# A change to a kernel

A Trainium2 kernel in raw Bass. Each change is traced through the code before it is run; then its result is given, and at the end why.

## The inputs

The reference program's inputs, by name, type and shape:

~~~text
x: float32 [2, 512, 128]
ctx_1024: float32 [2, 77, 128]
L0_xattn_in_proj_w: float32 [384, 128]
L0_xattn_in_proj_b: float32 [384]
L0_xattn_out_w: float32 [128, 128]
L0_xattn_out_b: float32 [128]
L0_xattn_score_w: float32 [1, 128]
L0_xattn_score_b: float32 [1]
L1_xattn_WQ1: float32 [128, 128]
L1_xattn_WK1: float32 [128, 128]
L1_xattn_WV1: float32 [128, 128]
L1_xattn_WQ2: float32 [128, 128]
L1_xattn_WK2: float32 [128, 128]
L1_xattn_WV2: float32 [128, 128]
L1_xattn_W_ff1: float32 [128, 512]
L1_xattn_b_ff1: float32 [512]
L1_xattn_W_ff2: float32 [512, 128]
L1_xattn_b_ff2: float32 [128]
L1_xattn_g1: float32 [128]
L1_xattn_be1: float32 [128]
L1_xattn_g2: float32 [128]
L1_xattn_be2: float32 [128]
L1_xattn_g3: float32 [128]
L1_xattn_be3: float32 [128]
L2_xattn_ln1_g: float32 [128]
L2_xattn_ln1_b: float32 [128]
L2_xattn_sa_wq: float32 [128, 128]
L2_xattn_sa_bq: float32 [128]
L2_xattn_sa_wk: float32 [128, 128]
L2_xattn_sa_bk: float32 [128]
L2_xattn_sa_wv: float32 [128, 128]
L2_xattn_sa_bv: float32 [128]
L2_xattn_sa_wo: float32 [128, 128]
L2_xattn_sa_bo: float32 [128]
L2_xattn_ln2_g: float32 [128]
L2_xattn_ln2_b: float32 [128]
L2_xattn_ca_wq: float32 [128, 128]
L2_xattn_ca_bq: float32 [128]
L2_xattn_ca_wk: float32 [128, 128]
L2_xattn_ca_bk: float32 [128]
L2_xattn_ca_wv: float32 [128, 128]
L2_xattn_ca_bv: float32 [128]
L2_xattn_ca_wo: float32 [128, 128]
L2_xattn_ca_bo: float32 [128]
L2_xattn_ln3_g: float32 [128]
L2_xattn_ln3_b: float32 [128]
L2_xattn_fc1_w: float32 [128, 512]
L2_xattn_fc1_b: float32 [512]
L2_xattn_fc2_w: float32 [512, 128]
L2_xattn_fc2_b: float32 [128]
L3_xattn_ln1_g: float32 [128]
L3_xattn_ln1_b: float32 [128]
L3_xattn_ln2_g: float32 [128]
L3_xattn_ln2_b: float32 [128]
L3_xattn_ln3_g: float32 [128]
L3_xattn_ln3_b: float32 [128]
L3_xattn_a1_wq: float32 [128, 128]
L3_xattn_a1_wk: float32 [128, 128]
L3_xattn_a1_wv: float32 [128, 128]
L3_xattn_a1_wo: float32 [128, 128]
L3_xattn_a1_bo: float32 [128]
L3_xattn_a2_wq: float32 [128, 128]
L3_xattn_a2_wk: float32 [128, 128]
L3_xattn_a2_wv: float32 [128, 128]
L3_xattn_a2_wo: float32 [128, 128]
L3_xattn_a2_bo: float32 [128]
L3_xattn_ff_w1: float32 [128, 1024]
L3_xattn_ff_b1: float32 [1024]
L3_xattn_ff_w2: float32 [512, 128]
L3_xattn_ff_b2: float32 [128]
L3_xattn_d_q1: float32 [1]
L3_xattn_d_k1: float32 [1]
L3_xattn_d_v1: float32 [1]
L3_xattn_d_w1: float32 [1]
L3_xattn_d_q2: float32 [1]
L3_xattn_d_k2: float32 [1]
L3_xattn_d_v2: float32 [1]
L3_xattn_d_w2: float32 [1]
~~~

## The kernel

This version passes the check below. Parts that the changes do not touch are left out, as marked.

~~~python
from contextlib import ExitStack
import numpy as np
import concourse.bass as bass
from concourse import mybir
F32 = mybir.dt.float32
BF16 = mybir.dt.bfloat16
F16 = mybir.dt.float16
I16 = mybir.dt.int16
ALU = mybir.AluOpType
ACT = mybir.ActivationFunctionType
AX = mybir.AxisListType.X
P = 128
D = 128
B, N, M = 2, 512, 77
H = 16
DH = D // H
QB = N // P
T = B * QB
NT = B * N
# ... lines 20 to 46 left out
BIAS = {"L1.ff": "L1_xattn_b_ff2", "L2.ca0": "L2_xattn_sa_bo", "L2.co": "L2_xattn_ca_bo", "L2.ff": "L2_xattn_fc2_b",
        "L3.ca0": "L3_xattn_a1_bo", "L3.co": "L3_xattn_a2_bo", "L3.ff": "L3_xattn_ff_b2"}
# ... lines 49 to 51 left out
SQUARE = ["L1_xattn_WK2", "L1_xattn_WV2", "L2_xattn_ca_wk", "L2_xattn_ca_wv", "L3_xattn_a2_wk", "L3_xattn_a2_wv",
# ... lines 53 to 56 left out
          "L3_xattn_a2_wq", "L3_xattn_a2_wo"]
SQUARE_LOAD = 6
BANDS = 4
V = H // BANDS
# ... lines 61 to 68 left out
PAIRS = 2 * B * V * QB
PROJECTED_AT, ADDED_AT, RSTD_AT, TURNED_AT, QUERIES_AT, CROSS_AT = 40, 40, 44, 48, 50, PAIRS + 2
HIDDEN = (2, 3, 6, 7)
PV_BEHIND = 2
FIRST_STATE_AT, FIRST_PROJECTED_AT, FIRST_TURNED_AT, FIRST_QUERIES_AT, FIRST_SWAPPED_AT = 19, 20, 24, 27, 28
MAX_SLOT = (1, 2, 0, 1, 2, 0, 1, 2) + (2, 0, 0, 1, 2, 0, 1, 2)
SCORE_SLOT = (2, 0, 1, 2, 0, 1, 1, 2) + (2, 0, 1, 2, 0, 1, 2, 0)
HIDDEN_1, OUTPUTS_1 = (2, 3, 4, 5), 6
HIDDEN_2, OUTPUTS_2 = (2, 3, 0, 1), 4
# ... lines 78 to 84 stand in the diff
        m = 0
        while m < M:
            block, p = divmod(h * M + m, P)
            n = min(M - m, P - p)
            yield h, m, n, block, p
            m += n
def rope_tables():
# ... lines 92 to 94 left out
    return np.stack([np.tile(np.concatenate([c, c]), (H, 1)), np.tile(np.concatenate([-s, s]), (H, 1))])
def build(nc, ins, out, stop=99):
    ctx = ExitStack()
    with ctx:
        def sb(name, shape, dt=F32):
            return ctx.enter_context(nc.sbuf_tensor(name, shape, dt))
        sems = {}
        families = {
            "one": (["L1.sa", "L1.ca"], dict(s=T, exp=T, t=T, pt=T, o=T, m=T, x=T)),
            "heads": (["L2.sa", "L2.ca"], dict(sc=0, max=4 * T, maxT=B * V, qs=B * V, s=8 * T, e=8 * T,
# ... lines 105 to 111 stand in the diff
            "norm": (["L2.ln1", "L2.ln2", "L2.ln3", "L3.ln1", "L3.ln2", "L3.ln3"], dict(xh=B)),
        }
        shared = {}
        for family, (stages, signals) in families.items():
            for signal, n in signals.items():
                for i, stage in enumerate(stages):
                    shared[f"{stage}.{signal}"] = (f"{family}.{signal}", i * n)
        def count(stage, signal):
            return shared.get(f"{stage}.{signal}", ("", 0))[1]
        def S(name):
            name = shared.get(name, (name, 0))[0]
            if name not in sems:
                sems[name] = ctx.enter_context(nc.semaphore(name.replace(".", "_")))
            return sems[name]
# ... lines 126 to 137 left out
        W = {n: wsq[:, i, :] for i, n in enumerate(SQUARE)}
# ... lines 139 to 142 left out
        ident, ident16 = sb("ident", [P, P]), sb("ident16", [P, P], BF16)
# ... lines 144 to 147 left out
        head_mask = sb("head_mask", [P, H])
# ... lines 149 to 158 left out
        xh = sb("xh", [P, T, D])
# ... lines 160 to 169 left out
        kc = sb("kc", [P, 4, B * M])
# ... lines 171 to 173 left out
        k12 = sb("k12", [P, B, V, M])
        vc2 = sb("vc2", [M, B, H, VW])
        km3 = sb("km3", [P, B, H, M], BF16)
        stats = sb("stats", [P, 8, 16])
        q_stack = sb("q_stack", [P, U * N], BF16)
        k_stack = sb("k_stack", [P, U * N], BF16)
# ... lines 180 to 185 stand in the diff
        l0_best = sb("l0_best", [B, 8])
        l0_next = sb("l0_next", [B, 8])
        onehot = sb("onehot", [P, B, QB, TOPK])
        onehotT = gel[0:TOPK, :, :].rearrange("r b (t n) -> r b t n", n=P)
        kept = sb("kept", [P, T])
        l0_xs = sb("l0_xs", [P, B * TOPK])
        l0_q = sb("l0_q", [P, B * TOPK])
        l0_qblk = e_buf[:, 1, 0:B * H * TOPK].rearrange("p (b n) -> p b n", b=B)
        l0_p = e_buf[0:80, 1, 512:512 + 4 * M].rearrange("p (n m) -> p n m", m=M)
        l0_st = sb("l0_st", [80, 3, 4])
        l0_pt = e_buf[0:M, 1, 1024:1024 + B * H * TOPK]
        l0_od = e_buf[:, 1, 1536:1536 + B * H * TOPK].rearrange("p (b h q) -> p b h q", b=B, h=H)
        l0_ot = sb("l0_ot", [P, B, TOPK])
        l0_ao = sb("l0_ao", [TOPK, B, D])
        q_int, k_int = q_stack[:, 0:NT], q_stack[:, NT:2 * NT]
        k_band = q_stack[:, 2 * NT:6 * NT].rearrange("p (v n) -> p v n", v=V)
        v_band = q_stack[:, 6 * NT:10 * NT].rearrange("p (t b h c) -> p t b h c", b=B, h=H, c=BAND)
# ... lines 203 to 205 left out
        flat_e = [qk[:, 0:FLAT]]
        flat_e += [e_buf[:, :, :].rearrange("p a n -> p (a n)")[:, i * FLAT:(i + 1) * FLAT] for i in range(2)]
# ... lines 208 to 221 left out
        ps = ctx.enter_context(nc.psum_tensor("ps", [P, 8, 512], F32))
        ps_flat = ps[:, :, :].rearrange("p b c -> p (b c)")
        def tile(a, i):
            return a[:, i * P:(i + 1) * P]
# ... lines 226 to 263 left out
        def _(sp):
# ... lines 265 to 290 left out
            if stop >= 3:
                for n in range(PAIRS):
                    done, value = turned(n)
                    sp.wait_ge(S("ints.rounded"), 2 * (n + 1))
# ... lines 295 to 298 left out
                for i in range(T):
                    done, value = turned(PAIRS + i)
                    sp.wait_ge(S("cross.rounded"), i + 1)
                    if i >= len(flat_turned):
                        sp.wait_ge(S("cross.keys"), i - len(flat_turned) + 1)
# ... lines 304 to 310 left out
        def _(pool):
# ... lines 312 to 314 left out
            pool.memset(ident[:, :], 0.0).then_inc(S("const.base"), 1)
            pool.memset(ident16[:, :], 0.0).then_inc(S("const.base"), 1)
# ... lines 317 to 325 left out
            select(ident[:, :], [[-1, P]], 0, 1, 1.0, ALU.not_equal).then_inc(S("const.made"), 1)
            select(ident16[:, :], [[-1, P]], 0, 1, 1.0, ALU.not_equal).then_inc(S("const.made"), 1)
            select(hide_q[:, :], [[-1, P]], 0, 1, MASKED, ALU.is_ge).then_inc(S("const.made"), 1)
            select(head_mask[:, :], [[-DH, H]], 0, 1, 0.0, ALU.is_ge).then_inc(S("const.made"), 1)
            pool.wait_ge(S("const.made"), 4)
            select(head_mask[:, :], [[DH, H]], DH - 1, -1, 0.0, ALU.is_ge).then_inc(S("const.made"), 1)
# ... lines 332 to 346 left out
            for v in range(V):
                pool.tensor_scalar(km2[:, :, v, :], kc2, band_mask[:, v:v + 1], 0.0, ALU.mult, ALU.add
                                   ).then_inc(S("ctx.masked"), 1)
                pool.tensor_scalar(k12[:, :, v, :], kc2, band_mask[:, v:v + 1], band_one[:, v:v + 1],
                                   ALU.mult, ALU.add).then_inc(S("ctx.masked"), 1)
# ... lines 352 to 355 left out
            def rstds_of(name, k):
                r = rstd[:, k * QB:(k + 1) * QB]
                pool.wait_ge(S("ln.mv"), ln_turn(name, k))
                pool.tensor_scalar(r, mv[:, k * QB:(k + 1) * QB, 1], EPS, None, ALU.add).then_inc(S("ln.ve"), 1)
                pool.wait_ge(S("ln.ve"), ln_turn(name, k))
                pool.tensor_tensor(r, r, minus_half[:, :], ALU.pow).then_inc(S("ln.rstd"), 1)
            def post_norm(name, be, k):
                pool.wait_ge(S(f"{name}.scaled"), count(name, "scaled") + k + 1)
# ... lines 364 to 366 left out
            def add_bias(name, free, k, halves):
                pool.wait_ge(S(free), count(*free.rsplit(".", 1)) + halves)
                bias = spread[:, SPREAD.index(BIAS[name]), :].unsqueeze(1).broadcast_to([P, QB, D])
                pool.tensor_tensor(half_rows(x, k), half_rows(x, k), bias, ALU.add).then_inc(S("add.biased"), 1)
# ... lines 371 to 373 left out
            def masked(b):
                pool.wait_ge(S("L2.sa.rope"), 2 * b + 2)
                for v in range(V):
                    pool.tensor_scalar(half(km[:, v, :], b), half(kT, b), band_mask[:, v:v + 1], 0.0, ALU.mult, ALU.add
                                       ).then_inc(S("L2.sa.keys"), 1)
# ... lines 379 to 427 left out
            def shift_pairs():
                def shift(n):
                    c = 2 * (n % 8)
                    pool.wait_ge(S("ints.nm"), n + 1)
                    pool.tensor_scalar(stats[:, 1, c:c + 2], stats[:, 0, c:c + 2], sders[:, 8:9], None, ALU.mult
                                       ).then_inc(S("ints.m"), 1)
                def rounded(n):
                    pool.wait_ge(S("ints.recip"), n // 2 + 1)
                    if n >= TURNING:
                        pool.wait_ge(*turned(n - TURNING))
                    for j in range(2):
                        c = 2 * (n % 8) + j
                        pool.tensor_scalar(t_rows[n % TURNING][:, j, :], e_ring[n % len(e_ring)][:, j, :],
                                          stats[:, 2, c:c + 1], 0.0, ALU.mult, ALU.add).then_inc(S("ints.rounded"), 1)
                for n in range(PAIRS + ROUND_BEHIND):
                    if n < PAIRS:
                        shift(n)
                    if n >= ROUND_BEHIND:
                        rounded(n - ROUND_BEHIND)
                    if n == RSTD_AT:
                        rstds_of("L3.ln2", 0)
            def flat_scaled():
                for i in range(T):
                    if i == 1:
                        rstds_of("L3.ln2", 1)
                    if i == 5:
                        for h in range(B):
                            add_bias("L3.co", "L3.ln2.xh", h, B)
                    e = flat_e[i % len(flat_e)].rearrange("p (h m) -> p h m", m=M)
                    pool.wait_ge(S("cross.recip"), i + 1)
                    pool.tensor_tensor(e, e, cr_rec[:, i % 4, :].unsqueeze(2).broadcast_to([P, H, M]), ALU.mult
                                       ).then_inc(S("cross.scaled"), 1)
            if stop >= 2:
                diagonals()
                rstds_of("L2.ln2", 1)
                add_bias("L2.co", "L2.ln2.xh", 1, B)
# ... lines 464 to 469 stand in the diff
            if stop >= 3:
                for h in range(B):
                    rstds_of("L3.ln1", h)
                    add_bias("L3.ca0", "L3.ln1.xh", h, h + 1)
                shift_pairs()
                flat_scaled()
                for h in range(B):
                    rstds_of("L3.ln3", h)
                for h in range(B):
                    add_bias("L3.ff", "L3.ln3.xh", h, B)
        @block.tensor
        def _(pe):
            def turn_half(src, ready, k, each=1, bank=None):
                bank = k if bank is None else bank
                pe.wait_ge(S(ready), count(*ready.rsplit(".", 1)) + each * (k + 1))
                for t in range(QB):
                    mm = pe.transpose(ps[:, bank, t * P:(t + 1) * P], src[:, k * QB + t, :], ident[:, :])
                mm.then_inc(S("state.turned"), 1)
            def turn_state(src, ready, each=1):
                for k in range(B):
                    turn_half(src, ready, k, each)
# ... lines 491 to 500 left out
            def single_head():
                def width(i):
                    return (i % QB + 1) * P if i < T else M
                def scores(i):
                    if i >= 2:
                        pe.wait_ge(S("one.exp"), i - 1)
                    b, n = i % T // QB, width(i)
                    keys = kT[:, b * N:b * N + n] if i < T else kc[:, 1, b * M:(b + 1) * M]
# ... lines 509 to 512 left out
                def turn(i):
                    pe.wait_ge(S("one.exp"), i + 1)
# ... lines 515 to 532 left out
                def queries(k):
                    pe.wait_ge(S("state.T"), state("L1.ca", k))
                    project("L1.ca", W["L1_xattn_WQ2"], k, k).then_inc(S("L1.ca.q.mm"), 1)
# ... lines 536 to 575 left out
            def out_rows(name, w2, k, bank=4):
# ... lines 577 to 581 left out
                mm.then_inc(S("add.o"), 1)
# ... lines 583 to 606 left out
            def project_half(name, wo, k, bank):
                pe.wait_ge(S("state.T"), state(name, k))
                for t in range(QB):
                    o = ps[:, bank, t * P:(t + 1) * P]
                    mm = pe.matmul(o, tile(xT, k * QB + t), wo, start=True, stop=True)
                mm.then_inc(S(f"{name}.o"), 1)
            def causal_maxima():
                for g in range(B * V):
                    b, v = divmod(g, V)
                    pe.wait_ge(S("L2.sa.keys"), g + 1)
# ... lines 617 to 647 left out
            def second_queries(k):
                pe.wait_ge(S("state.T"), state("L2.ca", k))
                project("L2.ca", W["L2_xattn_ca_wq"], k, 7).then_inc(S("L2.ca.q.mm"), 1)
# ... lines 651 to 653 left out
            def self_heads(between):
# ... lines 655 to 669 left out
                def outputs(m):
# ... lines 671 to 681 left out
                    mm.then_inc(S("heads.pv"), 1)
                last = B * V * QB
                for m in range(last + PV_BEHIND):
                    if m < last:
                        scores(m)
                    if m >= PV_BEHIND:
                        outputs(m - PV_BEHIND)
                        g = (m - PV_BEHIND) // QB - 1
                        if (m - PV_BEHIND) % QB == 0 and g >= 0:
                            if g >= 1:
                                pe.wait_ge(S("heads.out"), count("L2.sa", "out") + g)
                            if g == V:
                                pe.wait_ge(S("add.x"), count("L2.ca0", "x") + 1)
# ... lines 695 to 715 left out
            def cross_heads():
# ... lines 717 to 738 left out
                def outputs(g):
# ... lines 740 to 747 left out
                    mm.then_inc(S("heads.pv"), 1)
# ... lines 749 to 763 left out
                def rest():
# ... lines 765 to 837 left out
                    pe.wait_ge(S("add.x"), count("L2.co", "x") + 1)
# ... lines 839 to 845 left out
                    turn_half(xh, "L2.ln3.xh", 0, bank=7)
# ... lines 847 to 852 left out
                    after("out", V + 3)
                    turn(7)
                def second_outputs():
                    turn_half(xh, "L2.ca.out", 1, V, bank=7)
                    project_half("L2.co", W["L2_xattn_ca_wo"], 1, 6)
                return first_maxima, rest, last_turn, second_outputs
# ... lines 859 to 869 stand in the diff
                    for c in range(FLAT_BLOCKS):
                        mm = pe.matmul(ps[:, 6 + b, t * P:(t + 1) * P], v_flat[:, b, c, :],
                                       tile(flat_keys[i % len(flat_keys)], c), start=(c == 0),
                                       stop=(c == FLAT_BLOCKS - 1))
                    mm.then_inc(S("cross.pv"), 1)
# ... lines 875 to 897 stand in the diff
            pe.wait_ge(S("const.made"), 7)
            pe.wait_ge(S("x.loaded"), 16)
            for k in range(B):
                for t in range(QB):
                    mm = pe.transpose(ps[:, k, t * P:(t + 1) * P], x[:, k * QB + t, :], ident[:, :])
                mm.then_inc(S("L0.turned"), 1)
            pe.wait_ge(S("cols.loaded"), 16)
            pe.transpose(ps[:, 2, 0:NCOL], col_rows[:, :], ident[0:NCOL, 0:NCOL]).then_inc(S("cols.turned"), 1)
# ... lines 906 to 909 left out
            for b in range(B):
                mm = pe.transpose(ps[:, 2, 128 + b * M:128 + (b + 1) * M], ctx_rows[:, b, :], ident[0:M, 0:M])
            mm.then_inc(S("cols.turned"), 1)
            pe.wait_ge(S("inproj.loaded"), 32)
            for k in range(4):
                mm = pe.transpose(ps[:, 3, k * P:(k + 1) * P], in_proj[:, k, :], ident[:, :])
# ... lines 916 to 925 left out
            ctx_w = [(wT[:, 1, :], wT[:, 2, :], "L0_bv"), (W["L1_xattn_WK2"], W["L1_xattn_WV2"], None),
                     (W["L2_xattn_ca_wk"], W["L2_xattn_ca_wv"], "L2_xattn_ca_bv"),
                     (W["L3_xattn_a2_wk"], W["L3_xattn_a2_wv"], None)]
# ... lines 929 to 938 left out
            pe.matmul(ps[:, 1, 0:B * M], swap[:, :], kc[:, 2, :], start=True, stop=True).then_inc(S("ctx.swapped"), 1)
# ... lines 940 to 1009 left out
            if stop >= 2:
# ... lines 1011 to 1024 left out
                first_maxima, rest, last_turn, second_outputs = cross_heads()
# ... lines 1026 to 1036 left out
            if stop >= 3:
                for k in range(B):
                    turn_half(xh, "L3.ln1.xh", k)
                    qkv("L3.sa", W["L3_xattn_a1_wq"], W["L3_xattn_a1_wk"], W["L3_xattn_a1_wv"], k)
                def int_scores(n):
# ... lines 1042 to 1046 left out
                    if n >= 3:
                        pe.wait_ge(S("ints.exp"), 2 * (n - 2))
                    for j in (2 * pair, 2 * pair + 1):
                        r = slice(BAND * j, BAND * (j + 1))
                        mm = pe.matmul(ps[:, 2 * (n % 3) + j % 2, :], tile(q_int, b * QB + qb)[r, :],
                                       k_band[r, v, b * N:(b + 1) * N], start=True, stop=True)
                    mm.then_inc(S("ints.s"), 1)
                def int_outputs(n):
# ... lines 1055 to 1063 left out
                            pe.matmul(ps[BAND * band:BAND * (band + 1), 7, :], no_weight[:, :], half(k_int, b),
                                      start=True, stop=False)
                    for kb in range(QB):
                        for j in range(2):
                            band = 2 * pair + j
                            c = (j * QB + kb) * P
                            mm = pe.matmul(ps[BAND * band:BAND * (band + 1), 7, qb * P:(qb + 1) * P],
# ... lines 1071 to 1077 stand in the diff
                    if n >= VALUES_BEHIND:
                        int_outputs(n - VALUES_BEHIND)
                    if n == PROJECTED_AT:
                        project_half("L3.ca0", W["L3_xattn_a1_wo"], 0, 6)
                    if n == TURNED_AT:
                        turn_half(xh, "L3.ln2.xh", 0, bank=6)
                    if n == QUERIES_AT:
# ... lines 1085 to 1090 stand in the diff
                project_half("L3.co", W["L3_xattn_a2_wo"], 1, 5)
                gated_feed_forward("L3.ff", l3_w1, l3_w2)
        @block.scalar
        def _(act):
            def copy(o, i, sem):
                act.activation(o, i, ACT.Copy).then_inc(S(sem), 1)
            def state_out(name, g=None, b=None, halves=range(B), bank=None):
                for k in halves:
                    act.wait_ge(S("state.turned"), turnings(name, k))
                    turned_at = k if bank is None else bank
                    if g is None:
                        copy(half(xT, k), ps[:, turned_at, :], "state.T")
                    else:
                        act.activation(half(xT, k), ps[:, turned_at, :], ACT.Identity, scale=g, bias=b
                                       ).then_inc(S("state.T"), 1)
            def project_out(dst, mm, bank, sem, bias=None, halves=range(B)):
                for k in halves:
                    act.wait_ge(S(mm), k + 1)
                    if bias is None:
                        copy(half(dst, k), ps[:, bank + k, :], sem)
                    else:
                        act.activation(half(dst, k), ps[:, bank + k, :], ACT.Identity, bias=bias).then_inc(S(sem), 1)
            def single_head():
                def width(i):
                    return (i % QB + 1) * P if i < T else M
                def exps(i):
                    act.wait_ge(S("one.m"), i + 1)
                    if i >= 2:
                        act.wait_ge(S("one.t"), i - 1)
                    at = i % T
                    act.activation(e_buf[:, i % 2, 0:width(i)], ps[:, 2 + i % 2, 0:width(i)], ACT.Exp,
                                   bias=stats[:, 1, at:at + 1], scale=ONE_SCALE, accum_out=stats[:, 2, at:at + 1]
                                   ).then_inc(S("one.exp"), 1)
# ... lines 1124 to 1163 left out
            def self_exps():
                for n in range(2 * B * V * QB):
# ... lines 1166 to 1168 left out
                    if n >= len(e_ring):
                        act.wait_ge(S("heads.pv"), count("L2.sa", "pv") + (n - len(e_ring)) // 2 + 1)
                    act.activation(e_ring[n % len(e_ring)][:, :, 0:N - kb * P],
                                   ps[:, 2 * (n % 3):2 * (n % 3) + 2, 0:N - kb * P], ACT.Exp
# ... lines 1173 to 1179 left out
            def cross_exps():
                state_out("L2.ca0", halves=[1], bank=7)
                for n in range(2 * B * V):
                    act.wait_ge(S("heads.s"), count("L2.ca", "s") + n + 1)
                    if n < len(e_ring):
                        act.wait_ge(S("heads.pv"), count("L2.sa", "pv") + 4 * T)
                    else:
                        act.wait_ge(S("heads.pv"), count("L2.ca", "pv") + (n - len(e_ring)) // 2 + 1)
                    act.activation(e_ring[n % len(e_ring)][0:M, :, :],
                                   ps[0:M, 2 * SCORE_SLOT[n]:2 * SCORE_SLOT[n] + 2, :], ACT.Exp
# ... lines 1190 to 1194 left out
                    if n == 2 * V - 1:
                        state_out("L2.co", halves=[0], bank=7)
                third_state(0)
            def cross():
                def rounded(i):
                    act.wait_ge(S("cross.scaled"), i + 1)
                    if i >= len(flat_rows):
# ... lines 1202 to 1220 stand in the diff
                act.activation(half(xT, b), ps[:, 6 + b, :], ACT.Identity, scale=sders[:, 11:12]).then_inc(S("state.T"), 1)
            def outputs_out(b):
                act.wait_ge(S("ints.pv"), PAIRS // B * (b + 1))
                act.activation(half(xT, b), ps[:, 7, :], ACT.Identity, scale=sders[:, 10:11]).then_inc(S("state.T"), 1)
            for k in range(B):
                act.wait_ge(S("L0.turned"), k + 1)
                copy(half(xT, k), ps[:, k, :], "L0.xT")
            act.wait_ge(S("wT.turned"), 1)
            copy(wT[:, :, :].rearrange("p t d -> p (t d)"), ps[:, 3, :], "wT.made")
            act.wait_ge(S("cols.made"), 1)
            for layer, bias in enumerate((col("L0_xattn_in_proj_b", 1), None, col("L2_xattn_ca_bk"), None)):
                act.wait_ge(S("ctx.mm"), layer + 1)
                src = ps[:, (5, 6, 7, 0)[layer], 0:B * M]
                if bias is None:
                    copy(kc[:, layer, :], src, "ctx.k")
                else:
                    act.activation(kc[:, layer, :], src, ACT.Identity, bias=bias).then_inc(S("ctx.k"), 1)
            act.wait_ge(S("L0.picked"), 1)
            copy(l0_xs[:, :], ps[:, 3, 0:B * TOPK], "L0.picked.sb")
            act.wait_ge(S("L0.sub"), 1)
            act.activation(l0_p, l0_p, ACT.Exp, scale=HEAD_SCALE).then_inc(S("L0.exp"), 1)
            act.wait_ge(S("L0.t"), 1)
            copy(l0_pt, ps[0:M, 3, 0:B * 160], "L0.pt")
            act.wait_ge(S("L0.ao.mm"), 1)
            copy(l0_ao[:, :, :].rearrange("p b d -> p (b d)"), ps[0:TOPK, 7, 0:B * D], "L0.ao")
# ... lines 1246 to 1252 left out
            if stop >= 2:
# ... lines 1254 to 1268 left out
                act.wait_ge(S("heads.pv"), count("L2.ca", "pv") + B * V)
# ... lines 1270 to 1274 left out
            if stop >= 3:
                state_out("L3.sa", col("L3_xattn_ln1_g"), col("L3_xattn_ln1_b"))
                for n in range(PAIRS):
                    act.wait_ge(S("ints.m"), n + 1)
                    if n >= len(e_ring):
                        act.wait_ge(S("ints.rounded"), 2 * (n - len(e_ring) + 1))
                    for j in range(2):
                        c = 2 * (n % 8) + j
                        act.activation(e_ring[n % len(e_ring)][:, j, :], ps[:, 2 * (n % 3) + j, :], ACT.Exp,
                                       bias=stats[:, 1, c:c + 1], scale=sders[:, 8:9],
                                       accum_out=stats[:, 3, c:c + 1]).then_inc(S("ints.exp"), 1)
# ... lines 1286 to 1301 left out
        def _(dve):
            own = [0]
            def then(ins):
                own[0] += 1
                ins.then_inc(S("dve.own"), 1)
                dve.wait_ge(S("dve.own"), own[0])
# ... lines 1308 to 1315 left out
            def normal(name, k, to=None):
# ... lines 1317 to 1320 left out
                ins.then_inc(S(f"{name}.xh"), 1)
                if to is not None:
                    dve.wait_ge(S(f"{name}.xh"), count(name, "xh") + k + 1)
                    dve.tensor_tensor(half_rows(x, k), half_rows(xh, k),
                                      spread[:, to, :].unsqueeze(1).broadcast_to([P, QB, D]), ALU.mult
                                      ).then_inc(S(f"{name}.scaled"), 1)
# ... lines 1327 to 1331 left out
            def stats_of(ready, k, tiles):
                dve.wait_ge(S(ready), count(*ready.rsplit(".", 1)) + k + 1)
                for t in tiles:
                    ins = dve.bn_stats(st[:, k * QB + t, :], x[:, k * QB + t, :])
                then(ins)
            def means_of(k):
                for t in range(k * QB, (k + 1) * QB):
                    ins = dve.bn_aggr(mv[:, t, :], st[:, t, :])
                ins.then_inc(S("ln.mv"), 1)
            def cross_queries(k, bank):
                dve.wait_ge(S("L3.ca.q.mm"), k + 1)
                quantise(half(q_int, k), ps[:, bank, :], half(ta, k), sders[:, DQ2:DQ2 + 1]).then_inc(S("L3.ca.q"), 1)
            def add_to_x(name, bank, halves=range(B)):
                for k in halves:
                    dve.wait_ge(S(f"{name}.o"), count(name, "o") + k + 1)
                    dve.wait_ge(S(f"{name}.biased"), count(name, "biased") + k + 1)
                    dve.tensor_tensor(half_rows(x, k), bank_rows(bank + k), half_rows(x, k), ALU.add
                                      ).then_inc(S(f"{name}.x"), 1)
            def single_head():
                def width(i):
                    return (i % QB + 1) * P if i < T else M
                def maxima(i):
                    at = i % T
                    dve.wait_ge(S("one.s"), i + 1)
                    then(dve.tensor_reduce(stats[:, 0, at:at + 1], ps[:, 2 + i % 2, 0:width(i)], AX, ALU.max,
                                           negate=True))
                    dve.tensor_scalar(stats[:, 1, at:at + 1], stats[:, 0, at:at + 1], ONE_SCALE, None, ALU.mult
                                      ).then_inc(S("one.m"), 1)
                def added(i):
# ... lines 1361 to 1365 left out
                    dve.wait_ge(S("one.exp"), i + 1)
                    then(dve.reciprocal(stats[:, 3, at:at + 1], stats[:, 2, at:at + 1]))
                    dve.wait_ge(S("one.o"), i + 1)
                    dve.scalar_tensor_tensor(x[:, at, :], ps[:, 6 + i % 2, 0:P], stats[:, 3, at:at + 1], x[:, at, :],
                                             ALU.mult, ALU.add).then_inc(S("one.x"), 1)
# ... lines 1371 to 1404 left out
            def rotate(dst, raw, swapped, scale, sem, turn):
# ... lines 1406 to 1408 left out
                dve.tensor_tensor(half(dst[0], dst[1]), a, b, ALU.add).then_inc(S(sem), 1)
# ... lines 1410 to 1415 left out
            def head_shift(name, g, bank):
                b, v = divmod(g, V)
                dve.wait_ge(S("heads.maxT"), count(name, "maxT") + g + 1)
                dve.scalar_tensor_tensor(q_shift[:, b, v, :], half(qT, b), band_mask[:, v:v + 1], ps[:, bank, :],
                                         ALU.mult, ALU.add).then_inc(S("heads.qs"), 1)
            def head_copied(name, g, blocks):
                dve.wait_ge(S("heads.pv"), count(name, "pv") + blocks * (g + 1))
# ... lines 1423 to 1449 left out
            def cross_heads():
                def maxima(i):
# ... lines 1452 to 1457 left out
                    dve.tensor_reduce(nm, s, AX, ALU.max, negate=True).then_inc(S("heads.max"), 1)
# ... lines 1459 to 1500 left out
                add_to_x("L2.co", 7, [0])
                moments("L2.ln3", 0, "L2.co.x", 1)
# ... lines 1503 to 1511 left out
                add_to_x("L2.co", 5, [1])
                moments("L2.ln3", 1, "L2.co.x", 1)
                normal("L2.ln3", 1)
            def cross():
                def by_head(a):
                    return a.rearrange("p (h m) -> p h m", m=M)
                def banks_of(i):
                    return [by_head(ps[:, 3 * (i % 2) + g, 0:n * M]) for g, (_, n) in enumerate(CROSS_GROUPS)]
                def maxima(i):
# ... lines 1521 to 1536 stand in the diff
                    then(dve.tensor_tensor(cr_sum[:, i % 4, :], cr_sum[:, i % 4, :], sc(DW2).broadcast_to([P, H]), ALU.mult))
                    dve.reciprocal(cr_rec[:, i % 4, :], cr_sum[:, i % 4, :]).then_inc(S("cross.recip"), 1)
                def keys(i):
                    dve.wait_ge(*turned(PAIRS + i))
                    if i >= len(flat_keys):
                        dve.wait_ge(S("cross.pv"), i - len(flat_keys) + 1)
                    dve.tensor_scalar(flat_keys[i % len(flat_keys)], flat_turned[i % len(flat_turned)], QMAX, None,
                                      ALU.min).then_inc(S("cross.keys"), 1)
                def rest():
                    for i in range(2, T + FLAT_KEYS_BEHIND):
# ... lines 1547 to 1570 stand in the diff
            for v in range(V):
                ins = dve.tensor_reduce(band_one[:, v:v + 1],
                                        ident[:, :].rearrange("p (j c) -> p j c", c=BAND)[:, :, spare_row(v)],
                                        AX, ALU.add)
            ins.then_inc(S("bands.made"), 1)
            dve.memset(z3[:, :], 0.0)
            then(dve.memset(l0_zero, 0.0))
            dve.wait_ge(S("cols.turned"), 3)
            dve.tensor_copy(cols[:, :], ps[:, 2, 0:NCOL]).then_inc(S("cols.made"), 1)
            then(dve.tensor_copy(scalars[:, :], ps[:, 2, 64:73]))
# ... lines 1581 to 1584 left out
            dve.reciprocal(sders[:, 0:8], scalars[:, 0:8])
            for k in range(2):
                dve.scalar_tensor_tensor(sders[:, 8 + k:9 + k], sc(4 * k), HEAD_SCALE, sc(4 * k + 1),
                                         ALU.mult, ALU.mult)
                ins = dve.tensor_tensor(sders[:, 10 + k:11 + k], sc(4 * k + 2), sc(4 * k + 3), ALU.mult)
            then(ins)
            dve.wait_ge(S("L0.scores"), 1)
            then(dve.tensor_scalar(l0_sc, ps[0:2, 4, :], scalars[0:2, SCORE_B:SCORE_B + 1], None, ALU.add))
            then(dve.max(l0_best[:, :], l0_sc))
            then(dve.match_replace(l0_left, l0_best[:, :], l0_sc, TAKEN))
            then(dve.max(l0_next[:, :], l0_left))
            then(dve.memset(l0_next[:, TOPK - 8:8], TAKEN))
            then(dve.match_replace(l0_sc, l0_next[:, :], l0_left, TAKEN))
            then(dve.tensor_scalar(l0_sc, l0_sc, TAKEN, None, ALU.is_equal))
            then(dve.tensor_tensor_scan(l0_left, l0_sc, l0_zero, 0.0, ALU.add, ALU.add))
# ... lines 1600 to 1610 left out
            for b in range(B):
                r = ps[:, 4, 0:QB * B].rearrange("p (t b) -> p t b", b=B)[:, :, b]
                ins = dve.tensor_tensor(onehot[:, b, :, :], r.unsqueeze(2).broadcast_to([P, QB, TOPK]),
# ... lines 1614 to 1624 left out
            for b in range(B):
                ins = dve.tensor_tensor(
# ... lines 1627 to 1637 left out
            dve.tensor_tensor(l0_p, s, l0_st[:, 0, :].unsqueeze(2).broadcast_to([80, 4, M]), ALU.subtract
                              ).then_inc(S("L0.sub"), 1)
            dve.wait_ge(S("L0.exp"), 1)
# ... lines 1641 to 1651 left out
            dve.tensor_tensor(kc2, ta2, tb2, ALU.add).then_inc(S("ctx.rope"), 1)
            dve.wait_ge(S("ctx.rope"), 1)
            dve.wait_ge(S("ctx.k"), 4)
            quantise(kc[:, 3, :], kc[:, 3, :], ta[:, 0:B * M], sders[:, DK2:DK2 + 1]).then_inc(S("ctx.quant"), 1)
            dve.wait_ge(S("L0.oT.mm"), 1)
            for b in range(B):
                ins = dve.tensor_tensor(l0_od[:, b, :, :],
# ... lines 1659 to 1664 left out
            quantise(vc3[:, :, :].rearrange("p b d -> p (b d)"), vc[:, 3, :, :].rearrange("p b d -> p (b d)"),
                     tb[0:M, 0:B * D], sders[0:M, DV2:DV2 + 1]).then_inc(S("ctx.quant"), 1)
            for b in range(B):
                dve.wait_ge(S("L0.putT"), b + 1)
                dve.wait_ge(S("L0.kept"), b + 1)
                dve.tensor_tensor(half(xT, b), ps[:, b, :], half(xT, b), ALU.add).then_inc(S("state.T"), 1)
            def put_rows(b):
                dve.wait_ge(S("L0.put"), b + 1)
                for t in range(QB):
                    n = b * QB + t
                    dve.scalar_tensor_tensor(x[:, n, :], x[:, n, :], kept[:, n:n + 1], ps[:, b, t * P:(t + 1) * P],
                                             ALU.mult, ALU.add).then_inc(S("L0.x"), 1)
# ... lines 1677 to 1693 left out
            if stop >= 2:
                for k in range(B):
                    for side, src in enumerate((qT, kT)):
# ... lines 1697 to 1700 left out
                        dve.tensor_tensor(half(src, k), a, b, ALU.add).then_inc(S("L2.sa.rope"), 1)
# ... lines 1702 to 1721 left out
            if stop >= 3:
                def scaled(tmp, src, step):
# ... lines 1724 to 1738 left out
                def integers(dst, tmp):
                    bounded(tmp)
                    dve.tensor_scalar(dst, tmp, MAGIC, None, ALU.subtract).then_inc(S("L3.ints"), 1)
                def read_values(k):
                    dve.wait_ge(S("L3.sa.v.mm"), k + 1)
                    scaled(gel[:, k, :], ps[:, 6 + k, :], DV1).then_inc(S("L3.v.read"), 1)
# ... lines 1745 to 1759 left out
                def prepare(n):
# ... lines 1761 to 1764 left out
                    if n == 4:
                        integers(half(q_int, 1), half(ta, 1))
# ... lines 1767 to 1771 left out
                integers(half(q_int, 0), half(ta, 0))
# ... lines 1773 to 1775 left out
                def maxima(n):
                    c = 2 * (n % 8)
                    dve.wait_ge(S("ints.s"), n + 1)
                    dve.tensor_reduce(stats[:, 0, c:c + 2], ps[:, 2 * (n % 3):2 * (n % 3) + 2, :], AX, ALU.max,
                                      negate=True).then_inc(S("ints.nm"), 1)
                def recips(m):
                    s, r = (stats[:, k, 4 * (m % 4):4 * (m % 4) + 4] for k in (3, 2))
                    dve.wait_ge(S("ints.exp"), 4 * (m + 1))
                    then(dve.tensor_tensor(s, s, sc(DW1).broadcast_to([P, 4]), ALU.mult))
                    dve.reciprocal(r, s).then_inc(S("ints.recip"), 1)
                def keys(n):
                    dve.wait_ge(*turned(n))
                    if n >= len(t_keys):
# ... lines 1789 to 1795 stand in the diff
                    prepare(n)
                    m = n - ROUND_BEHIND
                    if 0 <= m < PAIRS and m % 2 == 0:
                        recips(m // 2)
                    if n >= KEYS_BEHIND:
                        keys(n - KEYS_BEHIND)
                    if n == ADDED_AT:
                        add_to_x("L3.ca0", 6, [0])
                    if n in (ADDED_AT + 1, ADDED_AT + 2):
                        t = 2 * (n - ADDED_AT - 1)
                        stats_of("L3.ca0.x", 0, (t, t + 1))
                    if n == ADDED_AT + 3:
                        means_of(0)
                    if n in (TURNED_AT - 2, TURNED_AT - 1):
                        dve.wait_ge(S("ln.rstd"), ln_turn("L3.ln2", 0))
                        for t in (2 * (n - TURNED_AT + 2), 2 * (n - TURNED_AT + 2) + 1):
                            ins = dve.tensor_scalar(xh[:, t, :], x[:, t, :], mv[:, t, 0:1], rstd[:, t:t + 1],
                                                    ALU.subtract, ALU.mult)
                        if n == TURNED_AT - 1:
                            ins.then_inc(S("L3.ln2.xh"), 1)
                    if n == QUERIES_AT + 2:
                        dve.wait_ge(S("L3.ca.q.mm"), 1)
                        then(dve.tensor_scalar(half(ta, 0), ps[:, 6, :], sders[:, DQ2:DQ2 + 1], MAGIC, ALU.mult, ALU.add))
                    if n == QUERIES_AT + 3:
                        then(dve.tensor_scalar(half(ta, 0), half(ta, 0), MAGIC - ZERO_POINT, MAGIC + QMAX - ZERO_POINT,
                                               ALU.max, ALU.min))
                    if n == QUERIES_AT + 4:
# ... lines 1823 to 1832 stand in the diff
                moments("L3.ln3", 1, "L3.co.x", 1)
                for n in range(B * FC):
                    k, c = divmod(n, FC)
                    if n == 1:
                        normal("L3.ln3", 1)
                    dve.wait_ge(S("L3.ff.gel"), n + 1)
                    dve.scalar_tensor_tensor(half(hid[:, c, :], k), ps[:, HIDDEN[2 * (n % 2)], :], col("L3_xattn_ff_b1", c),
                                             gel[:, n % 2, :], ALU.add, ALU.mult).then_inc(S("L3.ff.hid"), 1)
                add_to_x("L3.ff", 4)
def kernel(**inputs):
# ... lines 1843 to 1856 left out
    arrays, ins = {}, {}
    for name, value in given.items():
        arrays[f"in_{name}"] = value
        ins[name] = nc.dram_tensor(f"in_{name}", value.shape, mybir.dt.from_np(value.dtype),
# ... lines 1861 to 1865 left out
~~~

## The check

Each version is built for the chip and then run in the instruction-level simulator with its race detector on. The run must end, and the outputs must be finite and agree with the reference within bounds. A version can fail by a data race, a semaphore race, a deadlock, NaN or inf, wrong values, a read of memory that it has not written, or a refusal by the build. The simulator fills memory that was never written with NaN and refuses most reads of bytes that still belong to an earlier tile. The race detector takes semaphore waits and drains, with what follows from them, as order. Queue order serves between TensorE's matmuls and transposes, except in the row-tile case below; on another engine it does not order a compute instruction's write after an earlier compute instruction's read, whatever the distance. It also counts as data races, when nothing orders them, two engines on one PSUM bank and 32-partition quadrant, reads included; two matmuls from different row tiles of one tiling mode into one bank and quadrant; and two Pool instructions in which different Q7 cores both read or both write the same 16 partitions, the cores being counted from each operand's start partition. A wait on an engine's compute instruction covers its earlier compute instructions. Most reads of SBUF or PSUM bytes last written under another tensor's name are refused, padding included.

## Change 1, to the kernel above

~~~diff
--- before.py
+++ after.py
@@ -78,7 +78,8 @@
 CROSS_GROUPS = [(0, 6), (6, 6), (12, 4)]
 FLAT = H * M
 FLAT_BLOCKS = -(-FLAT // P)
-FLAT_ROUND_BEHIND, FLAT_KEYS_BEHIND, FLAT_VALUES_BEHIND = 2, 3, 4
+FLAT_SUMS_BEHIND, FLAT_ROUND_BEHIND, FLAT_KEYS_BEHIND, FLAT_VALUES_BEHIND = 2, 2, 4, 5
+MAX_AT = 320
 STOP = 3
 def flat_pieces():
     for h in range(H):
@@ -105,7 +106,7 @@
                                                pv=4 * T, o=B * V, ot=B * V, out=B * V)),
             "ints": (["L3.sa"], dict(s=PAIRS, nm=PAIRS, m=PAIRS, exp=2 * PAIRS, recip=PAIRS // 2, rounded=2 * PAIRS,
                                      pt=PAIRS, pv=PAIRS)),
-            "cross": (["L3.ca"], dict(s=T, sub=T, exp=T, recip=T, scaled=T, rounded=T, keys=T, pv=T, q=B)),
+            "cross": (["L3.ca"], dict(s=T, parts=T, mt=T, mtsb=T, sub=T, exp=T, recip=T, scaled=T, rounded=T, keys=T, pv=T, q=B)),
             "ff": (["L1.ff", "L2.ff", "L3.ff"], dict(h=B * FC, hid=B * FC)),
             "add": (["L1.ff", "L2.ca0", "L2.co", "L2.ff", "L3.ca0", "L3.co", "L3.ff"], dict(o=B, x=B, biased=B)),
             "postnorm": (["L1.ln1", "L1.ln2", "L1.ln3"], dict(xh=B, scaled=B, x=B)),
@@ -180,6 +181,9 @@
         sders = sb("sders", [P, 16])
         row_recip = sb("row_recip", [P, 2, QB, BANDS])
         cr_max, cr_sum, cr_rec = (sb(n, [P, 4, H]) for n in ("cr_max", "cr_sum", "cr_rec"))
+        max_parts = sb("max_parts", [P, 4, 2 * H], BF16)
+        max_turned = sb("max_turned", [2 * H, 2, P], BF16)
+        over_keys = kc[0:2 * H, :, :].rearrange("p l m -> p (l m)").bitcast(BF16).rearrange("p (h m) -> p h m", m=M)
         v_flat = sb("v_flat", [P, B, FLAT_BLOCKS, D], BF16)
         z3 = sb("z3", [P, 3])
         l0_sc, l0_left, l0_zero, tokrank = (e_buf[0:B, 0, k * N:(k + 1) * N] for k in range(4))
@@ -464,6 +468,9 @@
                 if stop >= 3:
                     pool.wait_ge(S("heads.pv"), count("L2.sa", "pv") + 4 * T)
                     pool.memset(v_band[:, :, :, :, :], 0.0).then_inc(S("L3.v.base"), 1)
+                    hi, rest = (ident[0:2 * H, k * H:(k + 1) * H].unsqueeze(2).broadcast_to([2 * H, H, M])
+                                for k in range(2))
+                    pool.tensor_tensor(over_keys, hi, rest, ALU.add).then_inc(S("L3.over"), 1)
                 for h in range(B):
                     rstds_of("L2.ln3", h)
                     add_bias("L2.ff", "L2.ln3.xh", h, h + 1)
@@ -859,11 +866,28 @@
             def cross():
                 def scores(i):
                     if i >= 2:
-                        pe.wait_ge(S("cross.sub"), i - 1)
+                        pe.wait_ge(S("cross.exp"), i - 1)
                     for g, (h0, n) in enumerate(CROSS_GROUPS):
                         mm = pe.matmul(ps[:, 3 * (i % 2) + g, 0:n * M], tile(q_int, i), km3[:, i // QB, h0:h0 + n, :],
                                        start=True, stop=True)
                     mm.then_inc(S("cross.s"), 1)
+                def turned_maxima(i):
+                    pe.wait_ge(S("cross.parts"), i + 1)
+                    pe.matmul(ps[0:2 * H, 3 * (i % 2) + 2, MAX_AT:MAX_AT + P], max_parts[:, i % 4, :], ident16[:, :],
+                              start=True, stop=True).then_inc(S("cross.mt"), 1)
+                    again(i, (0, 1))
+                def again(i, groups):
+                    for g in groups:
+                        h0, n = CROSS_GROUPS[g]
+                        pe.matmul(ps[:, 3 * (i % 2) + g, 0:n * M], tile(q_int, i), km3[:, i // QB, h0:h0 + n, :],
+                                  start=True, stop=False)
+                def subtract(i):
+                    pe.wait_ge(S("cross.mtsb"), i + 1)
+                    again(i, (2,))
+                    for g, (h0, n) in enumerate(CROSS_GROUPS):
+                        mm = pe.matmul(ps[:, 3 * (i % 2) + g, 0:n * M], max_turned[:, i % 2, :],
+                                       over_keys[:, h0:h0 + n, :], start=False, stop=True)
+                    mm.then_inc(S("cross.sub"), 1)
                 def outputs(i):
                     b, t = divmod(i, QB)
                     pe.wait_ge(S("cross.keys"), i + 1)
@@ -875,23 +899,29 @@
                 def first():
                     pe.wait_ge(S("cross.q"), 1)
                     pe.wait_ge(S("ints.exp"), 2 * PAIRS)
+                    pe.wait_ge(S("L3.over"), 1)
                     for i in range(2):
                         scores(i)
                 def rest():
                     pe.wait_ge(S("L3.vflat"), 16 * len(list(flat_pieces())))
                     for i in range(2, T + FLAT_VALUES_BEHIND):
                         if i == QB:
-                            turn_half(xh, "L3.ln2.xh", 1, bank=7)
                             queries(1, 7)
+                            subtract(i - 1)
                             pe.wait_ge(S("cross.q"), B)
                         if i < T:
                             scores(i)
+                        if 2 < i <= T and i != QB:
+                            subtract(i - 1)
+                        if i == QB - 1:
+                            turn_half(xh, "L3.ln2.xh", 1, bank=7)
                         if i >= FLAT_VALUES_BEHIND:
                             outputs(i - FLAT_VALUES_BEHIND)
+                        if i < T:
+                            turned_maxima(i)
                         if i == T:
-                            pe.wait_ge(S("cross.sub"), T)
-                            project_half("L3.co", W["L3_xattn_a2_wo"], 0, 4)
-                return first, rest
+                            project_half("L3.co", W["L3_xattn_a2_wo"], 0, 6)
+                return first, turned_maxima, subtract, rest
             def queries(k, bank):
                 pe.wait_ge(S("state.T"), state("L3.ca", k))
                 project("L3.ca", W["L3_xattn_a2_wq"], k, bank).then_inc(S("L3.ca.q.mm"), 1)
@@ -1071,7 +1101,7 @@
                                            v_band[:, kb, b, V * band + v, :], t_keys[n % len(t_keys)][:, c:c + P],
                                            start=False, stop=(v == V - 1 and qb == QB - 1 and kb == QB - 1))
                     mm.then_inc(S("ints.pv"), 1)
-                first, rest = cross()
+                first, turned_maxima, subtract, rest = cross()
                 for n in range(PAIRS + VALUES_BEHIND):
                     if n < PAIRS:
                         int_scores(n)
@@ -1085,6 +1115,13 @@
                         queries(0, 6)
                     if n == CROSS_AT:
                         first()
+                    if n == CROSS_AT + 1:
+                        turned_maxima(0)
+                    if n == CROSS_AT + 2:
+                        subtract(0)
+                    if n == CROSS_AT + 4:
+                        turned_maxima(1)
+                subtract(1)
                 project_half("L3.ca0", W["L3_xattn_a1_wo"], 1, 7)
                 rest()
                 turn_half(xh, "L3.ln3.xh", 0)
@@ -1202,19 +1239,34 @@
                         act.wait_ge(*turned(PAIRS + i - len(flat_rows)))
                     act.activation(flat_rows[i % len(flat_rows)][:, 0:FLAT], flat_e[i % len(flat_e)], ACT.Identity
                                    ).then_inc(S("cross.rounded"), 1)
-                for i in range(T + FLAT_ROUND_BEHIND):
-                    if i == 1:
-                        outputs_out(1)
-                    if i == 3:
+                def maxima_out(i):
+                    act.wait_ge(S("cross.mt"), i + 1)
+                    copy(max_turned[:, i % 2, :], ps[0:2 * H, 3 * (i % 2) + 2, MAX_AT:MAX_AT + P], "cross.mtsb")
+                def exps(i):
+                    act.wait_ge(S("cross.sub"), i + 1)
+                    if i >= len(flat_e):
+                        act.wait_ge(S("cross.rounded"), i - len(flat_e) + 1)
+                    for g, (h0, n) in enumerate(CROSS_GROUPS):
+                        ins = act.activation(flat_e[i % len(flat_e)][:, h0 * M:(h0 + n) * M],
+                                             ps[:, 3 * (i % 2) + g, 0:n * M], ACT.Exp, scale=sders[:, 9:10])
+                    ins.then_inc(S("cross.exp"), 1)
+                maxima_out(0)
+                exps(0)
+                maxima_out(1)
+                outputs_out(1)
+                exps(1)
+                rounded(0)
+                maxima_out(2)
+                for i in range(3, T + FLAT_ROUND_BEHIND):
+                    if i <= T:
+                        exps(i - 1)
+                    if i == QB - 1:
                         state_out("L3.ca", col("L3_xattn_ln2_g"), col("L3_xattn_ln2_b"), [1], 7)
                     if i < T:
-                        act.wait_ge(S("cross.sub"), i + 1)
-                        e = flat_e[i % len(flat_e)]
-                        act.activation(e, e, ACT.Exp, scale=sders[:, 9:10]).then_inc(S("cross.exp"), 1)
+                        maxima_out(i)
                     if i == T:
                         cross_out(0)
-                    if i >= FLAT_ROUND_BEHIND:
-                        rounded(i - FLAT_ROUND_BEHIND)
+                    rounded(i - FLAT_ROUND_BEHIND)
                 cross_out(1)
             def cross_out(b):
                 act.wait_ge(S("cross.pv"), QB * (b + 1))
@@ -1521,16 +1573,11 @@
                     m = cr_max[:, i % 4, :]
                     dve.wait_ge(S("cross.s"), i + 1)
                     for s, (h0, n) in zip(banks_of(i), CROSS_GROUPS):
-                        ins = dve.tensor_reduce(m[:, h0:h0 + n], s, AX, ALU.max)
+                        ins = dve.tensor_reduce(m[:, h0:h0 + n], s, AX, ALU.max, negate=True)
                     then(ins)
-                def shifted(i):
-                    m = cr_max[:, i % 4, :]
-                    if i >= len(flat_e):
-                        dve.wait_ge(S("cross.rounded"), i - len(flat_e) + 1)
-                    for s, (h0, n) in zip(banks_of(i), CROSS_GROUPS):
-                        ins = dve.tensor_tensor(by_head(flat_e[i % len(flat_e)][:, h0 * M:(h0 + n) * M]), s,
-                                                m[:, h0:h0 + n].unsqueeze(2).broadcast_to([P, n, M]), ALU.subtract)
-                    ins.then_inc(S("cross.sub"), 1)
+                    then(dve.tensor_copy(max_parts[:, i % 4, 0:H], m))
+                    dve.tensor_tensor(max_parts[:, i % 4, H:2 * H], m, max_parts[:, i % 4, 0:H], ALU.subtract
+                                      ).then_inc(S("cross.parts"), 1)
                 def recips(i):
                     dve.wait_ge(S("cross.exp"), i + 1)
                     then(dve.tensor_reduce(cr_sum[:, i % 4, :], by_head(flat_e[i % len(flat_e)]), AX, ALU.add))
@@ -1547,24 +1594,22 @@
                         if i == 2:
                             add_to_x("L3.ca0", 6, [1])
                             moments("L3.ln2", 1, "L3.ca0.x", 1)
+                        if 2 < i < T + FLAT_SUMS_BEHIND:
+                            recips(i - FLAT_SUMS_BEHIND)
                         if i == QB:
                             cross_queries(1, 7)
                         if i < T:
                             maxima(i)
-                            shifted(i)
                         if i == 2:
                             normal("L3.ln2", 1)
-                        if i <= T:
-                            recips(i - 1)
+                        if i == T + 1:
+                            add_to_x("L3.co", 6, [0])
+                            stats_of("L3.co.x", 0, range(QB))
+                            means_of(0)
                         if i >= FLAT_KEYS_BEHIND:
                             keys(i - FLAT_KEYS_BEHIND)
-                        if i == T:
-                            add_to_x("L3.co", 4, [0])
-                            stats_of("L3.co.x", 0, range(QB))
-                        if i == T + 1:
-                            means_of(0)
                     normal("L3.ln3", 0)
-                return maxima, shifted, recips, rest
+                return maxima, recips, rest
             dve.wait_ge(S("const.made"), 7)
             dve.tensor_reduce(band_mask[:, :], head_mask[:, :].rearrange("p (j v) -> p v j", v=V), AX, ALU.add
                               ).then_inc(S("bands.made"), 1)
@@ -1789,7 +1834,7 @@
                         dve.wait_ge(S("ints.pv"), n - len(t_keys) + 1)
                     dve.tensor_scalar(t_keys[n % len(t_keys)], t_turned[n % TURNING], QMAX, None, ALU.min
                                       ).then_inc(S("ints.pt"), 1)
-                cross_maxima, shifted, cross_recips, rest = cross()
+                cross_maxima, cross_recips, rest = cross()
                 for n in range(PAIRS + KEYS_BEHIND):
                     if n < PAIRS:
                         maxima(n)
@@ -1823,10 +1868,8 @@
                         dve.tensor_scalar(half(q_int, 0), half(ta, 0), MAGIC, None, ALU.subtract).then_inc(S("L3.ca.q"), 1)
                     if n == CROSS_AT:
                         cross_maxima(0)
-                        shifted(0)
                     if n == CROSS_AT + 2:
                         cross_maxima(1)
-                shifted(1)
                 cross_recips(0)
                 rest()
                 add_to_x("L3.co", 4, [1])
~~~

### Trace

1. The hunks, in order.
- Constants: `FLAT_SUMS_BEHIND` 2 is new; keys go 3→4 and values 4→5; `MAX_AT` is 320.
- Families: "cross" gains `parts`, `mt`, `mtsb`.
- Buffers: `max_parts` bf16 [P,4,32], `max_turned` bf16 [32,2,128], and `over_keys`, a bf16 view of `kc[0:32]`.
- Pool: writes `over_keys`, increments `L3.over`.
- PE `cross()`: `turned_maxima`, `again`, `subtract`; `scores` waits on `cross.exp`; the L3.co half 0 goes to bank 6.
- PE main loop: calls at CROSS_AT+1, +2, +4, and `subtract(1)` after the loop.
- ACT: `maxima_out`; `exps` reads PSUM and writes `flat_e`.
- DVE: negated maxima split into two bf16 parts; `shifted` removed; `recips` later; the L3.co add at T+1 from bank 6.

2. Shapes and legality. `kc` holds 4*154 = 616 fp32 per partition, that is 1232 bf16 = 16*77, so the view fits exactly. MAX_AT+128 = 448 ≤ 512, and group 2 covers columns 0..307, so the maxima lie beside the scores. The groups are 462, 462 and 308 columns, each within one bank. `turned_maxima` has K=128, 32 output partitions and bf16 operands. `subtract` has K=32, 128 output partitions and bf16 operands. ACT reads PSUM partitions 0:32 in fp32 and writes SBUF. Pool touches SBUF only, all operands starting at partition 0. Growth is 256 + 512 bytes per partition; the total cannot be formed.

3. Arithmetic. `over_keys[r,h,m]` = ident[r,h] + ident[r,16+h], which is 1 for r = h or r = 16+h. `max_turned` holds the high part in rows 0..15 and the remainder in rows 16..31. The product adds -max to every column of head h. Is precision lost? The scores are sums of eight integer products; two bf16 parts carry about 16 to 17 significant bits. The identity matmul into fp32 and the copy back to bf16 change nothing. `Exp` with `scale=sders[:, 9:10]` then sees the old argument. Closed.

4. Accumulation bits. In bank 3*(i%2)+2, `turned_maxima` uses start=True, which clears bits of quadrant 0; the Trainium skill's PSUM page says data stay. The scores of that group are redone by `again(i, (2,))` with start=True before the start=False add. Groups 0 and 1 are redone in `turned_maxima`, and nothing else touches those banks before `subtract(i)`: `scores(i+1)` has the other parity, and the rest uses banks 6 and 7. Row tiles: the K=32 product sits at row 0, and its partner in the bank is a full-K matmul of another tiling mode. The earlier 32-row `int_scores` are finished by `pe.wait_ge(S("ints.exp"), 2 * PAIRS)`.

5. Bank conflicts. `again` on groups 0 and 1 overwrites what DVE reduced; `cross.parts` ≥ i+1 covers the reductions. ACT reads group 2's bank in `maxima_out` while PE may write only groups 0 and 1; group 2 waits on `cross.mtsb`. `exps(i)` waits for `cross.sub` i+1, and `scores(i+2)` waits for `cross.exp` i+1. Closed.

6. `over_keys` against old readers of `kc`. PE's L1.ca scores precede the L2.sa outputs, so `pool.wait_ge(S("heads.pv"), ...+ 4*T)` covers them. Pool's own reads for `km2` and `k12` need more than queue order. PE waited on `L2.sa.keys`, incremented by later Pool instructions, before those outputs; a wait covers earlier ones, so the chain closes. A few `kc` readers, the writer of `km3` among them, are in lines left out. PE waits for `L3.over` in `first()`.

7. `flat_e` changes writer. Slot 0: did `shifted(0)` have protection that ACT lacks? `exps(0)` ← `cross.sub` 1 ← `mtsb` 1 ← `mt` 1 ← `parts` 1, issued by DVE at CROSS_AT after everything `shifted(0)` followed. Slot 1: `shifted(1)` stood after DVE's loop, since Pool may still read `e_buf`. `subtract(1)` stands after PE's loop, whose last `int_outputs` needs the last keys, turns and rounding. Closed. Slot reuse: `exps(3)` waits for `rounded` ≥ 1, reached before ACT's i=3; `exps(7)` at i=8 needs 5, and `rounded(4)` is at i=6. `rounded` follows `scaled`, which follows `recips`, so DVE's and Pool's accesses are covered too.

8. Small rings. `max_turned` slot 0 at i=2: `maxima_out(2)` waits for `mt` 3, from an instruction behind `subtract(0)` on PE. `max_parts` slot 0 at i=4: `maxima(4)` waits for `cross.s` 5, far behind `turned_maxima(0)`. DVE's read of the high part follows `then(dve.tensor_copy(...))`.

9. Cycles at the start. PE: scores 0 and 1, turned 0, subtract 0, turned 1, loop end, subtract 1, L3.ca0 projection. ACT: out 0, exps 0, out 1, `outputs_out(1)`, exps 1. `maxima_out(1)` needs `mt` 2, which needs `maxima(1)` at DVE's CROSS_AT+2; that precedes `cross_recips(0)`. The projection waits for `outputs_out(1)`, which waits only for PE's finished loop. No cycle.
Does `n == CROSS_AT + 4` = PAIRS+6 occur? It needs VALUES_BEHIND ≥ 7; that definition is left out. DVE's CROSS_AT+2 already needs KEYS_BEHIND ≥ 5, so a larger value for the outputs is plausible but not shown.

10. Trips 2 to 4. i=2: scores(2) needs exp 1; turned 2 needs parts 3; DVE then normalises half 1, whose rstd Pool makes at flat i=1 before waiting on `recip` 2. ACT's `rounded(0)` needs scaled 1, from `recips(0)`. i=3: scores(3), subtract(2), then `turn_half` in bank 7, then turned 3; ACT does exps(2), `state_out`, out 3, `rounded(1)`. i=4: `queries(1,7)` has its state; subtract(3) has `mtsb` 4; DVE's `recips(2)` needs exp 3, given by exps(2), and then `cross_queries` gives PE q=2. `scores(4)` follows. `subtract(3)` reads half 0 of `q_int`, while DVE writes half 1.

11. The end. PE i=8: subtract(7), `outputs(3)` on keys(3) from DVE i=7, then the projection on `cross_out(0)`, in that order on ACT after exps(7). `cross_out(0)` has read bank 6 before the projection overwrites it. DVE i=9: `recips(7)`, then `add_to_x("L3.co", 6, [0])`. `outputs(4..7)` use bank 7, read earlier by `cross_queries`. ACT's `rounded` ends at i=9 with 7; keys end at i=11; outputs end at i=12.
The removed `cross.sub` ≥ T wait guarded bank 4, now unused there. `turn_half(xh, "L3.ln3.xh", 0)` writes bank 0; its wait follows `recips(7)`, hence exp 8. Half 1 in bank 5 waits for `cross_out(1)`, after exps(7).

12. Semaphores. Each new one has a single incrementing engine and a monotone count. `cross.sub` moves wholly to PE, and all its DVE increments are gone. The order of `state.turned` and `state.T` increments is as before.

13. Weighing. No printed line yields a fault. The riskiest access is ACT's write into the `flat_e` slots in `e_buf`, closed by `subtract(1)` standing after PE's loop. The remaining doubts are the unseen VALUES_BEHIND, the `kc` readers in lines left out, the unseen ring lengths and the SBUF total. The forecast is a pass.

Verdict before the run: it passes the check (chance of passing: 80 in 100).

### Result

The version passed the check. It also gave the right result on a Trainium2 chip.

## Why change 1 passed

A near version failed with a data race:

~~~text
PsumBankConflict: PSUM bank conflict (core 0): Activation READ(ps) and the earlier PE WRITE(ps) both use PSUM bank 2, partitions 0-31, and nothing orders them: the earlier instruction is PE instruction #1739 and engine Activation is only synchronized with PE instructions through #1736.
Prior Instruction I-3555 :  PE Matmult out=[dt.float32@ps_set+1024:[[4096, 128], [1, 308]]] in=[dt.bfloat16@km3_set+924:[[2464, 128], [1, 308]], dt.bfloat16@q_stack_set:[[16384, 128], [1, 128]]] start_tensor_calc=True stop_tensor_calc=False tile_size=(128, 128) tile_position=(0, 0) 
[cut]
~~~

From that version to this one:

~~~diff
--- before.py
+++ after.py
@@ -876,11 +876,13 @@
                     pe.matmul(ps[0:2 * H, 3 * (i % 2) + 2, MAX_AT:MAX_AT + P], max_parts[:, i % 4, :], ident16[:, :],
                               start=True, stop=True).then_inc(S("cross.mt"), 1)
-                    again(i)
-                def again(i):
-                    for g, (h0, n) in enumerate(CROSS_GROUPS):
+                    again(i, (0, 1))
+                def again(i, groups):
+                    for g in groups:
+                        h0, n = CROSS_GROUPS[g]
                         pe.matmul(ps[:, 3 * (i % 2) + g, 0:n * M], tile(q_int, i), km3[:, i // QB, h0:h0 + n, :],
                                   start=True, stop=False)
                 def subtract(i):
                     pe.wait_ge(S("cross.mtsb"), i + 1)
+                    again(i, (2,))
                     for g, (h0, n) in enumerate(CROSS_GROUPS):
                         mm = pe.matmul(ps[:, 3 * (i % 2) + g, 0:n * M], max_turned[:, i % 2, :],
~~~

The tightest place is the PSUM bank that holds both the group 2 scores and the turned maxima: bank 2 for even trips, bank 5 for odd. ACT reads it in `maxima_out` after `cross.mt`, which `turned_maxima` increments. Any PE write to that bank issued after that increment must wait for the copy. The code does this: `again(i, (0, 1))` touches only the other two banks, and `again(i, (2,))` stands behind `pe.wait_ge(S("cross.mtsb"), i + 1)` in `subtract`.

The near version called `again(i)` over all groups right after the increment. Its message names a PE write of 308 fp32 columns at `ps_set+1024`, which is bank 2, group 2 (4*77 = 308), with `stop_tensor_calc=False`, so an `again` matmul. It is #1739, three after #1736, through which ACT was synchronized; #1736 is likely the maxima matmul, followed by groups 0, 1, 2. The ACT read on partitions 0-31 is likely the `maxima_out` copy; the message does not print it in full.

The columns are disjoint (0..307 against 320..447), but the deciding rule goes by bank and quadrant: the PSUM page says a different address in the same bank and quadrant still collides. The redo of group 2 is needed because the start=True maxima matmul in its bank clears the bits of quadrant 0, as the trace says; that reason does not reach groups 0 and 1, whose banks the maxima matmul does not touch.

The trace in hindsight. The forecast was right. Step 5 decided it: "group 2 waits on `cross.mtsb`" is exactly what the near version lacked, and step 4 gave the reason for the redo. Step 13 ranks the `flat_e` slots as "The riskiest access"; the near run points to group 2's bank instead, though step 5 had closed it. Step 3 rests on "sums of eight integer products", a count the printed lines do not settle; its precision claim is partly a guess. Step 6 rests on left-out `kc` readers, step 9 on the left-out VALUES_BEHIND. The result settles that the calls at `CROSS_AT + 4` occur, since without `turned_maxima(1)` ACT would wait for ever, and that the build has room.

To carry over. When a change puts a small result beside other data in one PSUM bank and another engine reads it, check every later TensorE write to that bank and quadrant, disjoint columns included, for a wait on that read.
